# A change to a kernel

A Trainium2 kernel in raw Bass. Each change is traced through the code before it is run; then its result is given, and at the end why.

## The inputs

The reference program's inputs, by name, type and shape:

~~~text
x: float32 [16, 256, 256]
cond_256: float32 [16, 64]
cond_64: float32 [16, 64]
mask_SxS_bk1: bool [256, 256]
L0_cond_input_basis: float32 [64, 256]
L0_cond_mode_to_rank: float32 [64, 64]
L0_cond_output_basis: float32 [64, 256]
L1_cond_Wq: float32 [256, 256]
L1_cond_Wk: float32 [256, 256]
L1_cond_Wv: float32 [256, 256]
L1_cond_Wo: float32 [256, 256]
L1_cond_g1w: float32 [256, 64]
L1_cond_g1b: float32 [256]
L1_cond_b1w: float32 [256, 64]
L1_cond_b1b: float32 [256]
L1_cond_g2w: float32 [256, 64]
L1_cond_g2b: float32 [256]
L1_cond_b2w: float32 [256, 64]
L1_cond_b2b: float32 [256]
L1_cond_gate_w: float32 [1024, 256]
L1_cond_hid_w: float32 [1024, 256]
L1_cond_out_w: float32 [256, 1024]
L2_cond_Wqkv: float32 [768, 256]
L2_cond_bqkv: float32 [768]
L2_cond_Wout: float32 [256, 256]
L2_cond_bout: float32 [256]
L2_cond_Wc1: float32 [256, 320]
L2_cond_bc1: float32 [256]
L2_cond_Wc2: float32 [16, 256]
L2_cond_bc2: float32 [16]
L2_cond_We1: float32 [256, 64]
L2_cond_be1: float32 [256]
L2_cond_We2: float32 [256, 256]
L2_cond_be2: float32 [256]
L2_cond_ln_g: float32 [256]
L2_cond_ln_b: float32 [256]
L3_cond_Wq: float32 [256, 256]
L3_cond_Wk: float32 [256, 256]
L3_cond_Wv: float32 [256, 256]
L3_cond_Wo: float32 [256, 256]
L3_cond_rms_scale: float32 [256]
L3_cond_Wc: float32 [512, 64]
L3_cond_bc: float32 [512]
~~~

## The kernel

This version passes the check below. Parts that the changes do not touch are left out, as marked.

~~~python
from contextlib import ExitStack
import numpy as np
import concourse.bass as bass
from concourse import mybir
F32 = mybir.dt.float32
F32R = mybir.dt.float32r
BF16 = mybir.dt.bfloat16
ALU = mybir.AluOpType
ACT = mybir.ActivationFunctionType
AX = mybir.AxisListType.X
P = 128
NBATCH, S, D = 16, 256, 256
H, HD = 16, 16
TC, DC = S // P, D // P
C = 64
HC = C // 2
CA = C + 1
FF = 1024
FC = FF // P
HG = 4
NG = H // HG
HW = 32
PBUF = 8
LAYERS = (1, 2, 3)
FI = 0.3 * 0.7
BIG = -1e30
SHIFT = 96
SCORE_ROWS, SHIFTED_ROWS = SHIFT, SHIFT + 2
G1, B1, G2, B2, C1, SPEC, RANK, FIELD, SILU = 0, 2, 4, 6, 8, 10, 11, 12, 14
NV = 15
class Event:
    def __init__(self, sem, per):
        self.sem, self.per = sem, per
    def at(self, b, k):
        return b * self.per + k
class Ring:
    def __init__(self, sem, banks, readers):
        self.banks, self.readers, self.uses = banks, readers, list(readers)
        self.full = Event(sem, len(readers))
    def bank(self, use):
        return self.banks[self.uses.index(use) % len(self.banks)]
    def wait_filled(self, eng, b, use):
        eng.wait_ge(self.full.sem, self.full.at(b, self.uses.index(use) + 1))
        return self.bank(use)
    def wait_free(self, pe, b, use):
        u, n = self.uses.index(use), len(self.banks)
        if u >= n:
            event, k = self.readers[self.uses[u - n]]
            pe.wait_ge(event.sem, event.at(b, k))
        else:
            event, _ = self.readers[self.uses[u::n][-1]]
            pe.wait_ge(event.sem, event.at(b, 0))
        return self.bank(use)
def order_of(layer):
    out = []
    def add(side, what, first=0, end=None):
        out.extend((side, what, n) for n in range(first, first + 1 if end is None else end))
    maxima_here = 11 if layer == 1 else H
    maxima_after = {h: 1 for h in range(H - maxima_here, H)} if layer == 1 else {h: 1 + (h == 9) for h in range(1, H)}
    head = lambda *steps: [("head", *step) for step in steps]
    between = {1: {1: head(["cond"]), 4: head(["squares"]), 7: head(["xn"]), 9: head(["xT"]), 11: [("next", "load")]},
               2: {0: head(["stage"]), 3: [("middle", "coh2")], 6: head(["xT"]), 10: head(["q"]), 12: head(["split", 0])},
               3: {0: [("tail", "resid")] + head(["stage"]), 5: [("back", "mod")], 6: head(["xT"]), 10: head(["q"]),
                   12: head(["split", 0])}}[layer]
    add("back", "vectors")
    maxima = 0
    for h in range(H):
        add("back", "probs", h)
        for step in between.get(h, ()):
            add(*step)
        if h % HG == 1 and h > HG:
            add("back", "pv", h // HG - 1)
        add("middle", "smax", maxima, maxima + maxima_after.get(h, 0))
        maxima += maxima_after.get(h, 0)
    assert maxima == maxima_here
    add("back", "pv", NG - 1)
    if layer == 1:
        add("head", "q")
        add("head", "split", 0)
        add("back", "tok")
        add("head", "k")
        add("head", "split", 1)
        add("back", "oT")
        add("head", "v")
        add("back", "wo")
    else:
        add("middle", "max")
        add("head", "k")
        add("head", "split", 1)
        add("back", "tok")
        if layer == 2:
            add("back", "sumv")
        add("head", "v")
        add("back", "oT")
        if layer == 2:
            add("head", "coh1")
        add("back", "wo")
    if layer == 1:
        add("middle", "smax", maxima_here, H - 3)
        add("next", "spec")
        add("middle", "smax", H - 3)
        add("back", "yn")
        add("middle", "smax", H - 2)
        add("next", "rank")
        add("middle", "smax", H - 1)
        add("back", "yT")
        add("middle", "max")
        add("back", "ffn", 0, FC)
        add("back", "down")
    else:
        add("next", "load")
    return out
def cond_resid_kernel(nc, ins, out):
    with ExitStack() as ctx:
        def sb(name, shape, dt=F32):
            return ctx.enter_context(nc.sbuf_tensor(name, shape, dt))
        def sem(name):
            return ctx.enter_context(nc.semaphore(name))
        banks = [ctx.enter_context(nc.psum_tensor(f"bank{i}", [P, 512], F32)) for i in range(8)]
        o_bank = banks[6:8]
        probs = sb("probs", [P, PBUF, TC, S])
        probs_flat = probs[:, :, :, :].rearrange("p h t s -> p (h t s)")
        class Carver:
            def __init__(self, flat):
                self.flat, self.at = flat, 0
            def __call__(self, shape):
                size = int(np.prod(shape[1:]))
                piece = self.flat[0:shape[0], self.at:self.at + size]
                self.at += size
                if len(shape) == 2:
                    return piece
                names = [f"d{i}" for i in range(len(shape) - 1)]
                return piece.rearrange(f"p ({' '.join(names)}) -> p {' '.join(names)}", **dict(zip(names, shape[1:])))
# ... lines 134 to 148 left out
        w_basis = sb("w_basis", [P, DC, C])
        w_outb = sb("w_outb", [C, D])
        w_gate, w_hid = sb("w_gate", [P, DC, FF]), sb("w_hid", [P, DC, FF])
        wqkvo = {1: sb("wqkvo1", [P, 4, DC, D])}
        for n, over in ((2, w_gate), (3, w_hid)):
            wqkvo[n] = over[:, :, :].rearrange("p a (b d) -> p (a b) d", d=D).rearrange("p (m c) d -> p m c d", c=DC)
        w_down = sb("w_down", [P, FC, D])
        w_c1 = sb("w_c1", [P, DC, D])
        w_c2 = sb("w_c2", [P, DC, H])
        bqk = sb("bqk", [P, 4])
        bv_rows, bout_rows = sb("bv_rows", [P, D]), sb("bout_rows", [P, D])
        bc2_rows = sb("bc2_rows", [P, H])
        w_mod = sb("w_mod", [CA, 2 * D])
        rms_rows = sb("rms_rows", [P, D])
# ... lines 163 to 171 left out
        vp = [sb(f"vp{i}", [P, TC, H, HW]) for i in range(2)]
        coh = [sb(f"coh{i}", [P, TC, H]) for i in range(2)]
        cur_f, cur_b = sb("cur_f", [P, NV]), sb("cur_b", [P, NV])
# ... lines 175 to 177 left out
        xt = sb("xt", [P, DC, S])
        qk = sb("qk", [P, 4, S])
        qk_hi, qk_lo = sb("qk_hi", [P, 4, S], F32R), sb("qk_lo", [P, 4, S], F32R)
        rowmax = sb("rowmax", [P, TC, H])
        nm_hi, nm_lo = sb("nm_hi", [H, S], F32R), sb("nm_lo", [H, S], F32R)
        rz = sb("rz", [P, TC, H])
        on = sb("on", [P, TC, D])
        ot = sb("ot", [P, DC, S])
# ... lines 186 to 209 left out
        s_ld0, s_ld = sem("s_ld0"), {n: sem(f"s_ld{n}") for n in LAYERS}
        s_memset = sem("s_memset")
        s_vch, s_pe0, s_act0, s_pool0 = sem("s_vch"), sem("s_pe0"), sem("s_act0"), sem("s_pool0")
        s_setup = sem("s_setup")
        def ev(name, per):
            return Event(sem(name), per)
# ... lines 216 to 219 left out
        th_ok, act1_ok, hm_ok = ev("th_ok", FC), ev("act1_ok", FC), ev("hm_ok", FC)
        c1_ok, zz_ok, ez_ok, coh_ok = ev("c1_ok", DC), ev("zz_ok", 1), ev("ez_ok", 1), ev("coh_ok", 3)
        sumv_ok = ev("sumv_ok", 1)
        rz_coh, on_field, attn2_ok = ev("rz_coh", 1), ev("on_field", TC), ev("attn2_ok", 1)
        rz_some, attn3_ok, sq3, ms3, inv3 = ev("rz_some", 1), ev("attn3_ok", 1), ev("sq3", TC), ev("ms3", 1), ev("inv3", 1)
        mod_full = ev("mod_full", 1)
        mod_l_ok, mod_ok, mod_sum, stored = ev("mod_l_ok", 1), ev("mod_ok", 2), ev("mod_sum", 3), ev("stored", 16)
        class Layer:
            def __init__(self, n):
                self.n = n
                self.cur_f, self.cur_b = ev(f"cur_f{n}", 1), ev(f"cur_b{n}", 1)
                self.staged, self.xt = ev(f"staged{n}", 1), ev(f"xt{n}", DC)
                self.q, self.k, self.vp = ev(f"q{n}", 1), ev(f"k{n}", 1), ev(f"vp{n}", 1)
                self.qk_hi, self.qk_lo, self.stacked = ev(f"qk_hi{n}", 2), ev(f"qk_lo{n}", 2), ev(f"stacked{n}", 16 * 6)
                self.rowmax, self.nm, self.shifted = ev(f"rowmax{n}", H), ev(f"nm{n}", 2), ev(f"shifted{n}", 32)
                self.probs, self.pv, self.o_raw = ev(f"probs{n}", H), ev(f"pv{n}", NG), ev(f"o_raw{n}", 2)
                self.rz, self.on, self.ot, self.x_new = ev(f"rz{n}", TC), ev(f"on{n}", TC), ev(f"ot{n}", 1), ev(f"x_new{n}", 1)
                head = {"spec": (h_spec_ok, 1), "rank": (h_rank_ok, 1), "cond": (x1_ok, 1)} if n == 1 else {}
                head |= {"xT": (self.xt, DC), "q": (self.q, 1), "k": (self.k, 1), "v": (self.vp, 1)}
                if n == 2:
                    head |= {"coh1": (c1_ok, DC), "coh2": (zz_ok, 1)}
                self.head = Ring(sem(f"head_full{n}"), banks[0:2], head)
                middle = {f"s{h}": (self.rowmax, h + 1) for h in range(H)} | {"max": (self.nm, 2)}
                self.middle = Ring(sem(f"middle_full{n}"), banks[2:4], middle)
                back = {f"p{h}": (self.probs, h + 1) for h in range(H)}
                back |= {"tok0": (self.on, 1), "tok1": (self.on, 2), "oT": (self.ot, 1)}
                back |= {"wo": ((y_ok, attn2_ok, attn3_ok)[n - 1], 1)}
                if n == 1:
                    back |= {"yT": (yt_ok, DC)} | {f"ffn{f}": (hm_ok, f + 1) for f in range(FC)} | {"down": (self.x_new, 1)}
                self.back = Ring(sem(f"back_full{n}"), banks[4:6], back)
        lay = {n: Layer(n) for n in LAYERS}
        L3 = lay[3]
        def run_layer(eng, L, step):
            order = order_of(L.n)
            def phase(b, par, *sides):
                for side, what, n in order:
                    if side in sides:
                        ahead = ("tail", "back", "middle", "head", "next").index(side) - 1
                        step(what, n, b + ahead, (par + ahead) % 2)
            phase(-3, 1, "next")
            phase(-2, 0, "head", "next")
            phase(-1, 1, "middle", "head", "next")
            phase(0, 0, "back", "middle", "head", "next")
            phase(1, 1, "tail", "back", "middle", "head", "next")
            with eng.Fori(1, NBATCH // 2 - 2) as j:
                phase(2 * j, 0, "tail", "back", "middle", "head", "next")
                phase(2 * j + 1, 1, "tail", "back", "middle", "head", "next")
            phase(NBATCH - 4, 0, "tail", "back", "middle", "head", "next")
            phase(NBATCH - 3, 1, "tail", "back", "middle", "head")
            phase(NBATCH - 2, 0, "tail", "back", "middle")
            phase(NBATCH - 1, 1, "tail", "back")
            phase(NBATCH, 0, "tail")
        def layer_gate(eng, n):
            if n == 1:
                eng.wait_ge(s_setup, 1)
            else:
                eng.wait_ge(lay[n - 1].x_new.sem, NBATCH)
            eng.wait_ge(s_ld[n], 16 * len(loads[n]))
        def rows(name, n):
            return ins[name].rearrange("(a d) -> a d", a=1).to_broadcast([n, ins[name].shape[0]])
        loads0 = [(ident, "ident"), (raw, "raw"), (raw_t, "raw_t"), (raw_t2, "raw_t2"), (below, "below"), (cond_a, "cond_a"),
                  (cond_w, "cond_w"), (we1, "we1"), (we2, "we2"), (be2, "be2"), (ln_gb, "ln_gb"), (pe_t, "pe_t"),
                  (w_basis, "w_basis"), (w_outb, "w_outb"), (mask_q, "mask_q"), (mask_k, "mask_k"),
                  (bqk, "bqk")]
        loads = {
            1: [(wqkvo[1], "wqkvo1"), (w_gate, "w_gate"), (w_hid, "w_hid"), (w_down, "w_down")],
            2: [(wqkvo[2], "wqkvo2"), (w_c1, "w_c1"), (w_c2, "w_c2"), (bv_rows, "bv"), (bout_rows, "bout"), (bc2_rows, "bc2")],
            3: [(wqkvo[3], "wqkvo3"), (w_mod, "w_mod"), (rms_rows, "rms")],
        }
        mark = {}
        block = ctx.enter_context(nc.Block())
        @block.vector
        def _(dve):
            count = [0]
            def link(a):
                count[0] += 1
                a.then_inc(s_vch, 1)
                dve.wait_ge(s_vch, count[0])
# ... lines 298 to 322 left out
            def eliminate(name):
                link(dve.tensor_copy(gj[:, HC:C], ident[0:HC, 0:HC]))
                for j in range(HC - 1):
                    link(dve.stream_shuffle(gj_row[:], gj[:], mask=[j] * 32))
                    link(dve.reciprocal(gj_c[:, 0:1], gj_row[:, j:j + 1]))
                    link(dve.scalar_tensor_tensor(gj_c[:, 1:2], gj[:, j:j + 1], gj_c[:, 0:1], below[:, j:j + 1], ALU.mult, ALU.mult))
                    link(dve.scalar_tensor_tensor(gj[:], gj_row[:], gj_c[:, 1:2], gj[:], ALU.mult, ALU.add))
                link(dve.tensor_tensor(gj_row[:, 0:HC], gj[:, 0:HC], ident[0:HC, 0:HC], ALU.mult))
                link(dve.tensor_reduce(gj_c[:, 2:3], gj_row[:, 0:HC], AX, ALU.add))
                mark[name] = count[0]
# ... lines 333 to 380 left out
            link(dve.tensor_copy(cvec[:, FIELD:FIELD + TC, :], banks[7][:, 0:TC * NBATCH].rearrange("p (t b) -> p t b", t=TC)))
            dve.wait_ge(s_memset, 19)
            dve.tensor_copy(fs[:, 0:1], fs[:, 1:2]).then_inc(s_setup, 1)
            for n in LAYERS:
                L = lay[n]
                hd, md, bk = L.head, L.middle, L.back
                def step(what, k, b, par):
                    if what == "load":
                        dve.wait_ge(L.xt.sem, L.xt.at(b, 0))
                        if n == 2:
                            dve.wait_ge(c1_ok.sem, c1_ok.at(b, 0))
                        dve.tensor_scalar(cur_f[:], cvec[:, :, b], 1.0, None, ALU.mult).then_inc(L.cur_f.sem, 1)
                    if what == "vectors":
                        if n == 1:
# ... lines 395 to 401 left out
                    if what == "xn":
                        dve.wait_ge(inv1.sem, inv1.at(b, 1))
                        for t in range(TC):
                            dve.tensor_scalar(xn[:, t, :], xres[:, b, t, :], stat[:, 2, t:t + 1], None, ALU.mult).then_inc(xn_ok.sem, 1)
                    if what == "stage":
                        dve.wait_ge(L.xt.sem, L.xt.at(b, 0))
                        dve.tensor_scalar(xn[:], xres[:, b, :, :], 1.0, None, ALU.mult).then_inc(L.staged.sem, 1)
                    if what == "k":
                        dve.wait_ge(L.qk_lo.sem, L.qk_lo.at(b, 0))
                        bank = hd.wait_filled(dve, b, "k")
                        if n == 2:
# ... lines 413 to 417 left out
                    if what == "split":
                        part = slice(DC * k, DC * (k + 1))
                        stands = (L.q, L.k)[k]
                        dve.wait_ge(stands.sem, stands.at(b, 1))
                        if k == 0:
                            dve.wait_ge(L.stacked.sem, L.stacked.at(b, 0))
                        elif not (isinstance(b, int) and b < 2):
                            dve.wait_ge(L.pv.sem, L.pv.at(b - 1, 0))
                        dve.tensor_copy(qk_hi[:, part, :], qk[:, part, :]).then_inc(L.qk_hi.sem, 1)
                    if what == "v" and n == 2:
                        if not (isinstance(b, int) and b < 2):
                            dve.wait_ge(L.pv.sem, L.pv.at(b - 1, 0))
                        bank = hd.wait_filled(dve, b, "v")
                        for t in range(TC):
                            a = dve.tensor_tensor(vp[par][:, t, :, 0:HD], bank[:, t * D:(t + 1) * D].rearrange("p (h d) -> p h d", h=H),
                                                  bv_rows[:, :].rearrange("p (h d) -> p h d", h=H), ALU.add)
                        a.then_inc(L.vp.sem, 1)
                    if what == "coh2":
                        bank = hd.wait_filled(dve, b, "coh2")
# ... lines 437 to 522 left out
                        dve.wait_ge(inv3.sem, inv3.at(b, 1))
                        for t in range(TC):
                            dve.scalar_tensor_tensor(y[:, t, :], y[:, t, :], statb[:, 2, t:t + 1], mod_a[:], ALU.mult, ALU.mult).then_inc(mod_sum.sem, 1)
                layer_gate(dve, n)
                run_layer(dve, L, step)
        @block.sync
        def _(sp):
            for tile, name in loads0:
                sp.dma_start(tile[:], ins[name]).then_inc(s_ld0, 16)
            sp.wait_ge(s_memset, 5)
            sp.dma_start(cvec[0:C, SPEC, :], ins["cond_a"][0:C, :]).then_inc(s_ld0, 16)
            sp.dma_start(cvec[0:C, RANK, :], ins["cond_64t"]).then_inc(s_ld0, 16)
            def load_layer(n):
                for tile, name in loads[n]:
                    src = ins[name]
                    if len(src.shape) == 1:
                        src = rows(name, P)
                    sp.dma_start(tile[:], src).then_inc(s_ld[n], 16)
            load_layer(1)
            for n in LAYERS:
                L = lay[n]
                if n == 2:
                    sp.wait_ge(lay[1].x_new.sem, NBATCH)
                    load_layer(2)
                    load_layer(3)
                def step(what, k, b, par):
                    if what == "load" and n == 1:
                        sp.wait_ge(x1_ok.sem, x1_ok.at(b, 0))
                        sp.wait_ge(s_memset, 1)
                        sp.dma_start(x_in[:], ins["x"][b].rearrange("(t p) d -> p t d", p=P)).then_inc(x_loaded.sem, 16)
                        sp.dma_start(xt_in[:], ins["x_t"][b]).then_inc(x_loaded.sem, 16)
                    if what == "split" and k == 1:
                        def stack(dst, part, first, row):
                            sp.dma_start(dst[HD * row:HD * (row + 1), :, :].bitcast(F32),
                                         part[:, first:first + DC, :].bitcast(F32)).then_inc(L.stacked.sem, 16)
                        sp.wait_ge(L.qk_hi.sem, L.qk_hi.at(b, 2))
                        stack(qs[par], qk_hi, 0, 0)
                        stack(qs[par], qk_hi, 0, 2)
                        stack(ks[par], qk_hi, DC, 0)
                        stack(ks[par], qk_hi, DC, 1)
                        sp.wait_ge(L.qk_lo.sem, L.qk_lo.at(b, 2))
                        stack(qs[par], qk_lo, 0, 1)
                        stack(ks[par], qk_lo, DC, 2)
                    if what == "max":
                        sp.wait_ge(L.nm.sem, L.nm.at(b, 2))
                        for r, part in enumerate((nm_hi, nm_lo)):
                            sp.dma_start(qs[par][SHIFT + r:SHIFT + r + 1, :, :].bitcast(F32),
                                         part[:, :].bitcast(F32)).then_inc(L.shifted.sem, 16)
                    if what == "resid":
                        sp.wait_ge(L3.x_new.sem, L3.x_new.at(b, 1))
                        sp.wait_ge(s_setup, 1)
                        sp.dma_start(out[b].rearrange("(t p) d -> p t d", p=P), xres[:, b, :, :]).then_inc(stored.sem, 16)
                run_layer(sp, L, step)
            sp.wait_ge(stored.sem, 16 * NBATCH)
        @block.gpsimd
        def _(pool):
            clears = [(ones[:], 1.0), (half[:], -0.5), (guard[:], 1e-6), (cvec[:], 0.0), (cvec[C:CA, SILU, :], 1.0)]
            for i in range(2):
                clears += [(qs[i][32:64, :, :].bitcast(F32), 0.0), (qs[i][64:96, :, :].bitcast(F32), 0.0),
                           (ks[i][32:64, :, :].bitcast(F32), 0.0), (ks[i][64:96, :, :].bitcast(F32), 0.0),
                           (ks[i][96:98, :, :].bitcast(F32), 1.0), (vp[i][:, :, :, HD:HW], 0.0), (vp[i][:, :, :, HD:HD + 1], 1.0)]
            assert len(clears) == 19
            for k, (tile, value) in enumerate(clears):
                if k:
                    pool.wait_ge(s_memset, k)
                pool.memset(tile, value).then_inc(s_memset, 1)
            pool.wait_ge(s_memset, len(clears))
            pool.wait_ge(s_vch, mark["var"])
            pool.tensor_tensor(fs[:, 3:4], fs[:, 2:3], half[0:NBATCH, 0:1], ALU.pow).then_inc(s_pool0, 1)
            for name in ("A", "C"):
                pool.wait_ge(s_vch, mark[name])
                pool.tensor_tensor(gj_c[:, 3:4], gj_c[:, 2:3], half[0:HC, 0:1], ALU.pow).then_inc(s_pool0, 1)
            for n in LAYERS:
                L = lay[n]
                def step(what, k, b, par):
                    if what == "squares":
                        rsqrt(b, stat, sq1, ms1, inv1)
                    if what == "split":
                        part = slice(DC * k, DC * (k + 1))
                        pool.wait_ge(L.qk_hi.sem, L.qk_hi.at(b, k + 1))
                        if k == 0:
                            pool.wait_ge(L.stacked.sem, L.stacked.at(b, 0))
                        pool.tensor_tensor(qk_lo[:, part, :], qk[:, part, :], qk_hi[:, part, :], ALU.subtract).then_inc(L.qk_lo.sem, 1)
                    if what == "yn":
                        rsqrt(b, statb, sq2, ms2, inv2)
                        pool.tensor_tensor(xres[:, b, :, :], xres[:, b, :, :], y[:], ALU.add).then_inc(xy_ok.sem, 1)
                    if what == "wo" and n == 2:
                        pool.wait_ge(attn2_ok.sem, attn2_ok.at(b, 1))
                        pool.tensor_tensor(xres[:, b, :, :], xres[:, b, :, :], y[:], ALU.add).then_inc(L.x_new.sem, 1)
                    if what == "resid":
                        pool.wait_ge(mod_sum.sem, mod_sum.at(b, 2))
                        pool.tensor_tensor(y[:], y[:], mod_s[:, :].rearrange("p (a d) -> p a d", a=1).to_broadcast([P, TC, D]), ALU.add)\
                            .then_inc(mod_sum.sem, 1)
                        pool.wait_ge(mod_sum.sem, mod_sum.at(b, 3))
                        pool.tensor_tensor(xres[:, b, :, :], xres[:, b, :, :], y[:], ALU.add).then_inc(L.x_new.sem, 1)
                    if what == "wo" and n == 3:
                        rsqrt(b, statb, sq3, ms3, inv3)
                    if what == "vectors" and n == 3:
                        pool.wait_ge(mod_ok.sem, mod_ok.at(b, 0))
                        pool.wait_ge(L.cur_b.sem, L.cur_b.at(b, 1))
                        pool.tensor_tensor(mod_l[:], ones[0:CA, :], cur_b[0:CA, SILU:SILU + 1].to_broadcast([CA, P]), ALU.mult).then_inc(mod_l_ok.sem, 1)
                def rsqrt(b, st, sq, ms, inv):
                    pool.wait_ge(sq.sem, sq.at(b, TC))
                    pool.tensor_tensor(st[:, 1, :], st[:, 0, :], guard[:], ALU.add).then_inc(ms.sem, 1)
                    pool.wait_ge(ms.sem, ms.at(b, 1))
                    pool.tensor_tensor(st[:, 2, :], st[:, 1, :], half[:], ALU.pow).then_inc(inv.sem, 1)
                layer_gate(pool, n)
                run_layer(pool, L, step)
        @block.scalar
        def _(act):
            act.wait_ge(s_ld0, 16 * (len(loads0) + 2))
            act.activation(th_c[:], cond_a[0:C, :], ACT.Tanh, scale=0.5).then_inc(s_act0, 1)
            act.wait_ge(s_vch, mark["E"])
            act.activation(fld[:, 2, :], banks[6][0:NBATCH, 0:S], ACT.Exp, bias=fs[:, 5:6],
                           accum_out=fs[:, 6:7]).then_inc(s_act0, 1)
            for n in LAYERS:
                L = lay[n]
                hd, md, bk = L.head, L.middle, L.back
                def step(what, k, b, par):
# ... lines 642 to 670 left out
                            a = act.activation(qk[:, 0:DC, :], bank[:, :].rearrange("p (c s) -> p c s", c=DC), ACT.Copy, scale=HD ** -0.5)
                        a.then_inc(L.q.sem, 1)
                    if what == "v" and n != 2:
                        if not (isinstance(b, int) and b < 2):
                            act.wait_ge(L.pv.sem, L.pv.at(b - 1, 0))
                        bank = hd.wait_filled(act, b, "v")
                        act.copy(vp[par][:, :, :, 0:HD], bank[:, :].rearrange("p (t h d) -> p t h d", t=TC, h=H)).then_inc(L.vp.sem, 1)
                    if what == "coh1":
                        bank = hd.wait_filled(act, b, "coh1")
# ... lines 680 to 705 left out
                    if what == "yT":
                        bank = bk.wait_filled(act, b, "yT")
                        for c in range(DC):
                            act.activation(yt[:, c, :], bank[:, c * S:(c + 1) * S], ACT.Identity, scale=cur_b[:, G2 + c:G2 + c + 1],
                                           bias=cur_b[:, B2 + c:B2 + c + 1]).then_inc(yt_ok.sem, 1)
                    if what == "ffn":
                        bank = bk.wait_filled(act, b, f"ffn{k}")
                        act.wait_ge(act1_ok.sem, act1_ok.at(b, max(k - 1, 0)))
                        act.activation(th[:, k % 2, :], bank[:, 0:S], ACT.Tanh, scale=0.5).then_inc(th_ok.sem, 1)
                layer_gate(act, n)
                run_layer(act, L, step)
        @block.tensor
        def _(pe):
            pe.wait_ge(s_ld0, 16 * (len(loads0) + 2))
            for v in range(10):
                pe.matmul(banks[4][:, v * NBATCH:(v + 1) * NBATCH], cond_w[:, v, :], cond_a[:], start=True, stop=True)
# ... lines 722 to 753 left out
            for t in range(TC):
                m = pe.transpose(banks[7][:, t * NBATCH:(t + 1) * NBATCH], fld[:, 1, t * P:(t + 1) * P], ident[0:NBATCH, 0:NBATCH])
            m.then_inc(s_pe0, 1)
            for n in LAYERS:
                L = lay[n]
                hd, md, bk = L.head, L.middle, L.back
                w = wqkvo[n]
                def outputs_first(bank, weights, acts):
                    for c in range(DC):
                        for i in range(DC):
                            m = pe.matmul(bank[:, c * S:(c + 1) * S], weights[:, i, c * P:(c + 1) * P], acts[:, i, :],
                                          start=(i == 0), stop=(i == DC - 1))
                    return m
                def tokens_first(bank, acts, weights, n_in=DC, width=D):
                    for t in range(TC):
                        for i in range(n_in):
                            m = pe.matmul(bank[:, t * width:(t + 1) * width], acts[:, i, t * P:(t + 1) * P], weights[:, i, :],
                                          start=(i == 0), stop=(i == n_in - 1))
                    return m
                def transposes(bank, src):
                    for c in range(DC):
                        for t in range(TC):
                            m = pe.transpose(bank[:, c * S + t * P:c * S + (t + 1) * P], src[:, t, c * P:(c + 1) * P], ident[:])
                    return m
                def step(what, k, b, par):
# ... lines 779 to 794 left out
                    if what == "xT":
                        if n == 1:
                            pe.wait_ge(xn_ok.sem, xn_ok.at(b, 2))
                        else:
                            pe.wait_ge(L.staged.sem, L.staged.at(b, 1))
                        hd.wait_free(pe, b, "xT")
                        transposes(hd.bank("xT"), xn).then_inc(hd.full.sem, 1)
                    if what in ("q", "k"):
                        pe.wait_ge(L.xt.sem, L.xt.at(b, 2))
                        hd.wait_free(pe, b, what)
                        outputs_first(hd.bank(what), w[:, "qk".index(what)], xt).then_inc(hd.full.sem, 1)
                    if what == "v":
                        hd.wait_free(pe, b, "v")
                        tokens_first(hd.bank("v"), xt, w[:, 2]).then_inc(hd.full.sem, 1)
                    if what == "coh1":
                        hd.wait_free(pe, b, "coh1")
# ... lines 811 to 824 left out
                    if what == "max":
                        pe.wait_ge(L.rowmax.sem, L.rowmax.at(b, H))
                        md.wait_free(pe, b, "max")
                        for t in range(TC):
                            m = pe.transpose(md.bank("max")[0:H, t * P:(t + 1) * P], rowmax[:, t, :], ident[:])
                        m.then_inc(md.full.sem, 1)
                    if what == "probs":
                        if k == 0:
                            pe.wait_ge(L.shifted.sem, L.shifted.at(b, 32))
                        bk.wait_free(pe, b, f"p{k}")
                        bank = bk.bank(f"p{k}")
                        for c in range(TC):
                            m = pe.matmul(bank[:, c * S:(c + 1) * S], ks[par][0:SHIFTED_ROWS, k, c * P:(c + 1) * P], qs[par][0:SHIFTED_ROWS, k, :],
# ... lines 838 to 866 left out
                    if what == "oT":
                        done = on_field if n == 2 else L.on
                        pe.wait_ge(done.sem, done.at(b, TC))
                        bk.wait_free(pe, b, "oT")
                        transposes(bk.bank("oT"), on).then_inc(bk.full.sem, 1)
                    if what == "wo":
                        pe.wait_ge(L.ot.sem, L.ot.at(b, 1))
                        bk.wait_free(pe, b, "wo")
                        tokens_first(bk.bank("wo"), ot, w[:, 3]).then_inc(bk.full.sem, 1)
                    if what == "yT":
                        pe.wait_ge(yn_ok.sem, yn_ok.at(b, 2))
                        bk.wait_free(pe, b, "yT")
                        transposes(bk.bank("yT"), yn).then_inc(bk.full.sem, 1)
                    if what == "ffn":
                        if k == 0:
# ... lines 882 to 888 left out
                    if what == "down":
                        bk.wait_free(pe, b, "down")
                        for f in range(FC):
                            if f == FC - 1:
                                pe.wait_ge(hm_ok.sem, hm_ok.at(b, FC))
                            for t in range(TC):
                                m = pe.matmul(bk.bank("down")[:, t * D:(t + 1) * D], hm[:, f, t * P:(t + 1) * P], w_down[:, f, :],
                                              start=(f == 0 and t == 0), stop=(f == FC - 1 and t == TC - 1))
                        m.then_inc(bk.full.sem, 1)
                    if what == "mod":
                        pe.wait_ge(mod_l_ok.sem, mod_l_ok.at(b, 1))
                        pe.wait_ge(L.o_raw.sem, L.o_raw.at(b, 0))
                        pe.matmul(o_bank[1][:, :], mod_l[:], w_mod[:], start=True, stop=True).then_inc(mod_full.sem, 1)
                layer_gate(pe, n)
                run_layer(pe, L, step)
def chunked(a):
    return np.ascontiguousarray(a.reshape(-1, P, a.shape[1]).transpose(1, 0, 2))
def by_dim(a):
    return np.moveaxis(a.reshape(*a.shape[:-1], H // DC, DC, HD), -3, -1).reshape(a.shape)
def position_table():
    pos = np.arange(S, dtype=np.float32)
    inv = np.float32(10000.0) ** np.repeat(np.arange(0, D, 2, dtype=np.float32) / np.float32(D), 2)
    return np.sin(pos[:, None] / inv[None, :]).astype(np.float32)
# ... lines 912 to 943 left out
def kernel(**inputs):
# ... lines 945 to 947 left out
    arrays, ins = {}, {}
    for name, a in layouts({k: np.asarray(a) for k, a in inputs.items()}).items():
        a = np.ascontiguousarray(a)
        arrays[f"in_{name}"] = a
        ins[name] = nc.dram_tensor(f"in_{name}", a.shape, mybir.dt.from_np(a.dtype), kind="ExternalInput").ap()
    out = nc.dram_tensor("out", (NBATCH, S, D), F32, kind="ExternalOutput").ap()
# ... lines 954 to 957 left out
~~~

## The check

Each version is built for the chip and then run in the instruction-level simulator with its race detector on. The run must end, and the outputs must be finite and agree with the reference within bounds. A version can fail by a data race, a semaphore race, a deadlock, NaN or inf, wrong values, a read of memory that it has not written, or a refusal by the build. The simulator fills memory that was never written with NaN and refuses most reads of bytes that still belong to an earlier tile. The race detector takes semaphore waits and drains, with what follows from them, as order. Queue order serves between TensorE's matmuls and transposes, except in the row-tile case below; on another engine it does not order a compute instruction's write after an earlier compute instruction's read, whatever the distance. It also counts as data races, when nothing orders them, two engines on one PSUM bank and 32-partition quadrant, reads included; two matmuls from different row tiles of one tiling mode into one bank and quadrant; and two Pool instructions in which different Q7 cores both read or both write the same 16 partitions, the cores being counted from each operand's start partition. A wait on an engine's compute instruction covers its earlier compute instructions. Most reads of SBUF or PSUM bytes last written under another tensor's name are refused, padding included.

## Change 1, to the kernel above

~~~diff
--- before.py
+++ after.py
@@ -22,6 +22,8 @@
 HW = 32
 PBUF = 8
 LAYERS = (1, 2, 3)
+AHEAD = {"tail": -1, "back": 0, "middle": 1, "head": 2, "next": 3}
+FIRST_ALONE, LAST_ALONE = 2, NBATCH - 4
 FI = 0.3 * 0.7
 BIG = -1e30
 SHIFT = 96
@@ -29,10 +31,12 @@
 G1, B1, G2, B2, C1, SPEC, RANK, FIELD, SILU = 0, 2, 4, 6, 8, 10, 11, 12, 14
 NV = 15
 class Event:
-    def __init__(self, sem, per):
-        self.sem, self.per = sem, per
+    def __init__(self, sem, per, base=0):
+        self.sem, self.per, self.base = sem, per, base
     def at(self, b, k):
-        return b * self.per + k
+        return b * self.per + (k + self.base)
+    def after(self, batches):
+        return Event(self.sem, self.per, self.base + batches * self.per)
 class Ring:
     def __init__(self, sem, banks, readers):
         self.banks, self.readers, self.uses = banks, readers, list(readers)
@@ -110,6 +114,24 @@
     else:
         add("next", "load")
     return out
+def merged(ending, starting):
+    whole = order_of(starting[0][0]) if starting else []
+    anchors = [("probs", h) for h in range(H)] + [("pv", g) for g in range(NG)] + [("tok", 0), ("oT", 0), ("wo", 0)]
+    have = [(what, k) for _, what, k, _ in ending]
+    if not all(a in have for a in anchors):
+        return ending + starting
+    after, rest = {}, list(starting)
+    last = None
+    for side, what, k in whole:
+        if side == "back" and (what, k) in anchors:
+            last = (what, k)
+        elif rest and rest[0][1:3] == (what, k):
+            after.setdefault(last, []).append(rest.pop(0))
+    assert not rest
+    out = after.get(None, [])
+    for step in ending:
+        out = out + [step] + after.get(step[1:3], [])
+    return out
 def cond_resid_kernel(nc, ins, out):
     with ExitStack() as ctx:
         def sb(name, shape, dt=F32):
@@ -149,9 +171,10 @@
         w_basis = sb("w_basis", [P, DC, C])
         w_outb = sb("w_outb", [C, D])
         w_gate, w_hid = sb("w_gate", [P, DC, FF]), sb("w_hid", [P, DC, FF])
-        wqkvo = {1: sb("wqkvo1", [P, 4, DC, D])}
-        for n, over in ((2, w_gate), (3, w_hid)):
-            wqkvo[n] = over[:, :, :].rearrange("p a (b d) -> p (a b) d", d=D).rearrange("p (m c) d -> p m c d", c=DC)
+        wqkvo1 = sb("wqkvo1", [P, 4, DC, D])
+        wqkvo3 = w_hid[:, :, :].rearrange("p a (b d) -> p (a b) d", d=D).rearrange("p (m c) d -> p m c d", c=DC)
+        wqkv = {1: wqkvo1, 2: wqkvo1, 3: wqkvo3}
+        w_out = {1: wqkvo1[:, 3], 2: w_gate[:, :, 0:D], 3: wqkvo3[:, 3]}
         w_down = sb("w_down", [P, FC, D])
         w_c1 = sb("w_c1", [P, DC, D])
         w_c2 = sb("w_c2", [P, DC, H])
@@ -225,15 +248,15 @@
         mod_full = ev("mod_full", 1)
         mod_l_ok, mod_ok, mod_sum, stored = ev("mod_l_ok", 1), ev("mod_ok", 2), ev("mod_sum", 3), ev("stored", 16)
         class Layer:
-            def __init__(self, n):
+            PER_BATCH = {"cur_f": 1, "cur_b": 1, "staged": 1, "xt": DC, "q": 1, "k": 1, "vp": 1, "qk_hi": 2, "qk_lo": 2,
+                         "stacked": 16 * 6, "rowmax": H, "nm": 2, "shifted": 32, "probs": H, "pv": NG, "o_raw": 2,
+                         "rz": TC, "on": TC, "ot": 1, "x_new": 1}
+            def __init__(self, n, before):
                 self.n = n
-                self.cur_f, self.cur_b = ev(f"cur_f{n}", 1), ev(f"cur_b{n}", 1)
-                self.staged, self.xt = ev(f"staged{n}", 1), ev(f"xt{n}", DC)
-                self.q, self.k, self.vp = ev(f"q{n}", 1), ev(f"k{n}", 1), ev(f"vp{n}", 1)
-                self.qk_hi, self.qk_lo, self.stacked = ev(f"qk_hi{n}", 2), ev(f"qk_lo{n}", 2), ev(f"stacked{n}", 16 * 6)
-                self.rowmax, self.nm, self.shifted = ev(f"rowmax{n}", H), ev(f"nm{n}", 2), ev(f"shifted{n}", 32)
-                self.probs, self.pv, self.o_raw = ev(f"probs{n}", H), ev(f"pv{n}", NG), ev(f"o_raw{n}", 2)
-                self.rz, self.on, self.ot, self.x_new = ev(f"rz{n}", TC), ev(f"on{n}", TC), ev(f"ot{n}", 1), ev(f"x_new{n}", 1)
+                for name, per in self.PER_BATCH.items():
+                    self.__dict__[name] = before.__dict__[name].after(NBATCH) if before else ev(name, per)
+                if n == 2:
+                    self.staged = before.staged
                 head = {"spec": (h_spec_ok, 1), "rank": (h_rank_ok, 1), "cond": (x1_ok, 1)} if n == 1 else {}
                 head |= {"xT": (self.xt, DC), "q": (self.q, 1), "k": (self.k, 1), "v": (self.vp, 1)}
                 if n == 2:
@@ -247,45 +270,39 @@
                 if n == 1:
                     back |= {"yT": (yt_ok, DC)} | {f"ffn{f}": (hm_ok, f + 1) for f in range(FC)} | {"down": (self.x_new, 1)}
                 self.back = Ring(sem(f"back_full{n}"), banks[4:6], back)
-        lay = {n: Layer(n) for n in LAYERS}
+        lay = {}
+        for n in LAYERS:
+            lay[n] = Layer(n, lay.get(n - 1))
         L3 = lay[3]
-        def run_layer(eng, L, step):
-            order = order_of(L.n)
-            def phase(b, par, *sides):
-                for side, what, n in order:
-                    if side in sides:
-                        ahead = ("tail", "back", "middle", "head", "next").index(side) - 1
-                        step(what, n, b + ahead, (par + ahead) % 2)
-            phase(-3, 1, "next")
-            phase(-2, 0, "head", "next")
-            phase(-1, 1, "middle", "head", "next")
-            phase(0, 0, "back", "middle", "head", "next")
-            phase(1, 1, "tail", "back", "middle", "head", "next")
-            with eng.Fori(1, NBATCH // 2 - 2) as j:
-                phase(2 * j, 0, "tail", "back", "middle", "head", "next")
-                phase(2 * j + 1, 1, "tail", "back", "middle", "head", "next")
-            phase(NBATCH - 4, 0, "tail", "back", "middle", "head", "next")
-            phase(NBATCH - 3, 1, "tail", "back", "middle", "head")
-            phase(NBATCH - 2, 0, "tail", "back", "middle")
-            phase(NBATCH - 1, 1, "tail", "back")
-            phase(NBATCH, 0, "tail")
-        def layer_gate(eng, n):
-            if n == 1:
-                eng.wait_ge(s_setup, 1)
-            else:
-                eng.wait_ge(lay[n - 1].x_new.sem, NBATCH)
-            eng.wait_ge(s_ld[n], 16 * len(loads[n]))
+        def run_layers(eng, steps_of):
+            steps = {n: steps_of(n) for n in LAYERS}
+            def phase(n, b):
+                return [(n, what, k, b + AHEAD[side]) for side, what, k in order_of(n) if 0 <= b + AHEAD[side] < NBATCH]
+            def run(phase_steps):
+                for n, what, k, b in phase_steps:
+                    steps[n](what, k, b, b % 2)
+            for n in LAYERS:
+                for b in range(-3 if n == 1 else LAST_ALONE - NBATCH, FIRST_ALONE):
+                    run(merged(phase(n - 1, b + NBATCH), phase(n, b)) if n > 1 and b <= 1 else phase(n, b))
+                with eng.Fori(FIRST_ALONE // 2, LAST_ALONE // 2) as j:
+                    for par in range(2):
+                        for side, what, k in order_of(n):
+                            steps[n](what, k, 2 * j + (par + AHEAD[side]), (par + AHEAD[side]) % 2)
+                if n == LAYERS[-1]:
+                    for b in range(LAST_ALONE, NBATCH + 2):
+                        run(phase(n, b))
         def rows(name, n):
             return ins[name].rearrange("(a d) -> a d", a=1).to_broadcast([n, ins[name].shape[0]])
         loads0 = [(ident, "ident"), (raw, "raw"), (raw_t, "raw_t"), (raw_t2, "raw_t2"), (below, "below"), (cond_a, "cond_a"),
                   (cond_w, "cond_w"), (we1, "we1"), (we2, "we2"), (be2, "be2"), (ln_gb, "ln_gb"), (pe_t, "pe_t"),
                   (w_basis, "w_basis"), (w_outb, "w_outb"), (mask_q, "mask_q"), (mask_k, "mask_k"),
                   (bqk, "bqk")]
-        loads = {
-            1: [(wqkvo[1], "wqkvo1"), (w_gate, "w_gate"), (w_hid, "w_hid"), (w_down, "w_down")],
-            2: [(wqkvo[2], "wqkvo2"), (w_c1, "w_c1"), (w_c2, "w_c2"), (bv_rows, "bv"), (bout_rows, "bout"), (bc2_rows, "bc2")],
-            3: [(wqkvo[3], "wqkvo3"), (w_mod, "w_mod"), (rms_rows, "rms")],
-        }
+        loads1 = [(wqkvo1, "wqkvo1"), (w_gate, "w_gate"), (w_hid, "w_hid"), (w_down, "w_down"),
+                  (w_c1, "w_c1"), (w_c2, "w_c2"), (bv_rows, "bv"), (bout_rows, "bout"), (bc2_rows, "bc2"),
+                  (w_mod, "w_mod"), (rms_rows, "rms")]
+        def start_layers(eng):
+            eng.wait_ge(s_setup, 1)
+            eng.wait_ge(s_ld[1], 16 * len(loads1))
         mark = {}
         block = ctx.enter_context(nc.Block())
         @block.vector
@@ -381,11 +398,11 @@
             link(dve.tensor_copy(cvec[:, FIELD:FIELD + TC, :], banks[7][:, 0:TC * NBATCH].rearrange("p (t b) -> p t b", t=TC)))
             dve.wait_ge(s_memset, 19)
             dve.tensor_copy(fs[:, 0:1], fs[:, 1:2]).then_inc(s_setup, 1)
-            for n in LAYERS:
+            def steps_of(n):
                 L = lay[n]
                 hd, md, bk = L.head, L.middle, L.back
                 def step(what, k, b, par):
-                    if what == "load":
+                    if what == "load" and n != 3:
                         dve.wait_ge(L.xt.sem, L.xt.at(b, 0))
                         if n == 2:
                             dve.wait_ge(c1_ok.sem, c1_ok.at(b, 0))
@@ -405,6 +422,7 @@
                             dve.tensor_scalar(xn[:, t, :], xres[:, b, t, :], stat[:, 2, t:t + 1], None, ALU.mult).then_inc(xn_ok.sem, 1)
                     if what == "stage":
                         dve.wait_ge(L.xt.sem, L.xt.at(b, 0))
+                        dve.wait_ge(L.x_new.sem, lay[n - 1].x_new.at(b, 1))
                         dve.tensor_scalar(xn[:], xres[:, b, :, :], 1.0, None, ALU.mult).then_inc(L.staged.sem, 1)
                     if what == "k":
                         dve.wait_ge(L.qk_lo.sem, L.qk_lo.at(b, 0))
@@ -421,11 +439,11 @@
                         dve.wait_ge(stands.sem, stands.at(b, 1))
                         if k == 0:
                             dve.wait_ge(L.stacked.sem, L.stacked.at(b, 0))
-                        elif not (isinstance(b, int) and b < 2):
+                        elif not (isinstance(b, int) and b < 2 and n == 1):
                             dve.wait_ge(L.pv.sem, L.pv.at(b - 1, 0))
                         dve.tensor_copy(qk_hi[:, part, :], qk[:, part, :]).then_inc(L.qk_hi.sem, 1)
                     if what == "v" and n == 2:
-                        if not (isinstance(b, int) and b < 2):
+                        if not (isinstance(b, int) and b < 2 and n == 1):
                             dve.wait_ge(L.pv.sem, L.pv.at(b - 1, 0))
                         bank = hd.wait_filled(dve, b, "v")
                         for t in range(TC):
@@ -523,8 +541,9 @@
                         dve.wait_ge(inv3.sem, inv3.at(b, 1))
                         for t in range(TC):
                             dve.scalar_tensor_tensor(y[:, t, :], y[:, t, :], statb[:, 2, t:t + 1], mod_a[:], ALU.mult, ALU.mult).then_inc(mod_sum.sem, 1)
-                layer_gate(dve, n)
-                run_layer(dve, L, step)
+                return step
+            start_layers(dve)
+            run_layers(dve, steps_of)
         @block.sync
         def _(sp):
             for tile, name in loads0:
@@ -532,20 +551,21 @@
             sp.wait_ge(s_memset, 5)
             sp.dma_start(cvec[0:C, SPEC, :], ins["cond_a"][0:C, :]).then_inc(s_ld0, 16)
             sp.dma_start(cvec[0:C, RANK, :], ins["cond_64t"]).then_inc(s_ld0, 16)
-            def load_layer(n):
-                for tile, name in loads[n]:
-                    src = ins[name]
-                    if len(src.shape) == 1:
-                        src = rows(name, P)
-                    sp.dma_start(tile[:], src).then_inc(s_ld[n], 16)
-            load_layer(1)
-            for n in LAYERS:
+            for tile, name in loads1:
+                src = ins[name]
+                if len(src.shape) == 1:
+                    src = rows(name, P)
+                sp.dma_start(tile[:], src).then_inc(s_ld[1], 16)
+            def steps_of(n):
                 L = lay[n]
-                if n == 2:
-                    sp.wait_ge(lay[1].x_new.sem, NBATCH)
-                    load_layer(2)
-                    load_layer(3)
                 def step(what, k, b, par):
+                    if what == "load" and n == 2 and isinstance(b, int) and b == 0:
+                        sp.wait_ge(L.vp.sem, L.vp.at(0, 0))
+                        sp.dma_start(wqkvo1[:, 0:3], ins["wqkvo2"][:, 0:3]).then_inc(s_ld[2], 16)
+                    if what == "vectors" and n == 2 and isinstance(b, int) and b == 0:
+                        sp.wait_ge(hm_ok.sem, hm_ok.at(NBATCH, 0))
+                        sp.dma_start(w_out[2], ins["wqkvo2"][:, 3]).then_inc(s_ld[3], 16)
+                        sp.dma_start(wqkvo3, ins["wqkvo3"]).then_inc(s_ld[3], 16)
                     if what == "load" and n == 1:
                         sp.wait_ge(x1_ok.sem, x1_ok.at(b, 0))
                         sp.wait_ge(s_memset, 1)
@@ -572,7 +592,8 @@
                         sp.wait_ge(L3.x_new.sem, L3.x_new.at(b, 1))
                         sp.wait_ge(s_setup, 1)
                         sp.dma_start(out[b].rearrange("(t p) d -> p t d", p=P), xres[:, b, :, :]).then_inc(stored.sem, 16)
-                run_layer(sp, L, step)
+                return step
+            run_layers(sp, steps_of)
             sp.wait_ge(stored.sem, 16 * NBATCH)
         @block.gpsimd
         def _(pool):
@@ -592,7 +613,7 @@
             for name in ("A", "C"):
                 pool.wait_ge(s_vch, mark[name])
                 pool.tensor_tensor(gj_c[:, 3:4], gj_c[:, 2:3], half[0:HC, 0:1], ALU.pow).then_inc(s_pool0, 1)
-            for n in LAYERS:
+            def steps_of(n):
                 L = lay[n]
                 def step(what, k, b, par):
                     if what == "squares":
@@ -626,8 +647,9 @@
                     pool.tensor_tensor(st[:, 1, :], st[:, 0, :], guard[:], ALU.add).then_inc(ms.sem, 1)
                     pool.wait_ge(ms.sem, ms.at(b, 1))
                     pool.tensor_tensor(st[:, 2, :], st[:, 1, :], half[:], ALU.pow).then_inc(inv.sem, 1)
-                layer_gate(pool, n)
-                run_layer(pool, L, step)
+                return step
+            start_layers(pool)
+            run_layers(pool, steps_of)
         @block.scalar
         def _(act):
             act.wait_ge(s_ld0, 16 * (len(loads0) + 2))
@@ -635,7 +657,7 @@
             act.wait_ge(s_vch, mark["E"])
             act.activation(fld[:, 2, :], banks[6][0:NBATCH, 0:S], ACT.Exp, bias=fs[:, 5:6],
                            accum_out=fs[:, 6:7]).then_inc(s_act0, 1)
-            for n in LAYERS:
+            def steps_of(n):
                 L = lay[n]
                 hd, md, bk = L.head, L.middle, L.back
                 def step(what, k, b, par):
@@ -671,8 +693,10 @@
                             a = act.activation(qk[:, 0:DC, :], bank[:, :].rearrange("p (c s) -> p c s", c=DC), ACT.Copy, scale=HD ** -0.5)
                         a.then_inc(L.q.sem, 1)
                     if what == "v" and n != 2:
-                        if not (isinstance(b, int) and b < 2):
+                        if not (isinstance(b, int) and b < 2 and n == 1):
                             act.wait_ge(L.pv.sem, L.pv.at(b - 1, 0))
+                        if n == 3 and isinstance(b, int) and b < 2:
+                            act.wait_ge(sumv_ok.sem, sumv_ok.at(NBATCH - 2 + b, 1))
                         bank = hd.wait_filled(act, b, "v")
                         act.copy(vp[par][:, :, :, 0:HD], bank[:, :].rearrange("p (t h d) -> p t h d", t=TC, h=H)).then_inc(L.vp.sem, 1)
                     if what == "coh1":
@@ -712,8 +736,9 @@
                         bank = bk.wait_filled(act, b, f"ffn{k}")
                         act.wait_ge(act1_ok.sem, act1_ok.at(b, max(k - 1, 0)))
                         act.activation(th[:, k % 2, :], bank[:, 0:S], ACT.Tanh, scale=0.5).then_inc(th_ok.sem, 1)
-                layer_gate(act, n)
-                run_layer(act, L, step)
+                return step
+            start_layers(act)
+            run_layers(act, steps_of)
         @block.tensor
         def _(pe):
             pe.wait_ge(s_ld0, 16 * (len(loads0) + 2))
@@ -754,10 +779,10 @@
             for t in range(TC):
                 m = pe.transpose(banks[7][:, t * NBATCH:(t + 1) * NBATCH], fld[:, 1, t * P:(t + 1) * P], ident[0:NBATCH, 0:NBATCH])
             m.then_inc(s_pe0, 1)
-            for n in LAYERS:
+            def steps_of(n):
                 L = lay[n]
                 hd, md, bk = L.head, L.middle, L.back
-                w = wqkvo[n]
+                w = wqkv[n]
                 def outputs_first(bank, weights, acts):
                     for c in range(DC):
                         for i in range(DC):
@@ -797,10 +822,17 @@
                             pe.wait_ge(xn_ok.sem, xn_ok.at(b, 2))
                         else:
                             pe.wait_ge(L.staged.sem, L.staged.at(b, 1))
+                        if n > 1 and isinstance(b, int) and b == 0:
+                            pe.wait_ge(L.k.sem, L.k.at(0, 0))
+                            pe.wait_ge(L.vp.sem, L.vp.at(0, 0))
+                            if n == 3:
+                                pe.wait_ge(zz_ok.sem, zz_ok.at(NBATCH, 0))
                         hd.wait_free(pe, b, "xT")
                         transposes(hd.bank("xT"), xn).then_inc(hd.full.sem, 1)
                     if what in ("q", "k"):
                         pe.wait_ge(L.xt.sem, L.xt.at(b, 2))
+                        if n == 2 and isinstance(b, int) and b == 0:
+                            pe.wait_ge(s_ld[2], 16)
                         hd.wait_free(pe, b, what)
                         outputs_first(hd.bank(what), w[:, "qk".index(what)], xt).then_inc(hd.full.sem, 1)
                     if what == "v":
@@ -831,6 +863,11 @@
                     if what == "probs":
                         if k == 0:
                             pe.wait_ge(L.shifted.sem, L.shifted.at(b, 32))
+                        if n > 1 and isinstance(b, int) and b == 0 and k < 2:
+                            if n == 2:
+                                pe.wait_ge(L.x_new.sem, L.x_new.at(0, 0))
+                            else:
+                                pe.wait_ge(attn2_ok.sem, attn2_ok.at(NBATCH, 0))
                         bk.wait_free(pe, b, f"p{k}")
                         bank = bk.bank(f"p{k}")
                         for c in range(TC):
@@ -871,8 +908,10 @@
                         transposes(bk.bank("oT"), on).then_inc(bk.full.sem, 1)
                     if what == "wo":
                         pe.wait_ge(L.ot.sem, L.ot.at(b, 1))
+                        if n == 2 and isinstance(b, int) and b == 0:
+                            pe.wait_ge(s_ld[3], 32)
                         bk.wait_free(pe, b, "wo")
-                        tokens_first(bk.bank("wo"), ot, w[:, 3]).then_inc(bk.full.sem, 1)
+                        tokens_first(bk.bank("wo"), ot, w_out[n]).then_inc(bk.full.sem, 1)
                     if what == "yT":
                         pe.wait_ge(yn_ok.sem, yn_ok.at(b, 2))
                         bk.wait_free(pe, b, "yT")
@@ -899,8 +938,9 @@
                         pe.wait_ge(mod_l_ok.sem, mod_l_ok.at(b, 1))
                         pe.wait_ge(L.o_raw.sem, L.o_raw.at(b, 0))
                         pe.matmul(o_bank[1][:, :], mod_l[:], w_mod[:], start=True, stop=True).then_inc(mod_full.sem, 1)
-                layer_gate(pe, n)
-                run_layer(pe, L, step)
+                return step
+            start_layers(pe)
+            run_layers(pe, steps_of)
 def chunked(a):
     return np.ascontiguousarray(a.reshape(-1, P, a.shape[1]).transpose(1, 0, 2))
 def by_dim(a):
~~~

### Trace

**Step 1. The hunks.**
- `AHEAD`, `FIRST_ALONE` = 2, `LAST_ALONE` = 12: phase constants.
- `Event` gains `base` and `after`: wait values shift.
- `merged`: interleaves one layer's last phases with the next layer's first.
- `wqkv`, `w_out`: layer 2 q/k/v weights move into `wqkvo1`, its output weights into `w_gate[:, :, 0:D]`; layer 3 stays over `w_hid`.
- `Layer`: the semaphores in `PER_BATCH` are shared by the layers. Rings keep their own `*_full{n}`.
- `run_layers` replaces `run_layer`; `layer_gate` goes, `start_layers` comes.
- `loads1`: 11 loads on `s_ld[1]`.
- DVE: no `load` for layer 3; `stage` waits on `x_new`; guards narrow to `n == 1`.
- SP: three late weight loads on `s_ld[2]` and `s_ld[3]`.
- ACT: `v` guard, `sumv_ok` wait.
- PE: waits at `xT`, `q`/`k`, `probs`, `wo`; new weight views.

**Step 2. Phases.** Layer 1 runs b = -3..1, then `Fori(1, 6)` gives 2..11. Layer 2 starts with b = -4..1 beside layer 1 phases 12..17. At b = -4 `starting` is empty, since next would be -1. At -3 only `load` 0 starts; at -2 head 0 and next 1; at -1 middle 0, head 1, next 2. At b = 0 the ending list is empty (batch 15 was back in phase 15, layer 1 has no tail), so `return ending + starting` serves. Layer 3 ends with 12..17, with tail 15 in phase 16. Each batch occurs once per side. Parity: a loop tail at par 0 gives (-1) % 2 = 1 for batch 2j-1. It agrees.

**Step 3. Does `merged` lose or reorder steps?** It walks `whole` and pops `rest[0]` in the same order; `assert not rest` closes loss. While b < 0 no back step starts, so skipping anchors loses nothing. Each engine uses the same list, so their orders agree.

**Step 4. Counting bases.** `xt` has 2 per batch: layer 2 batch 0 waits `at(0, 2)` = 34, after 32 from layer 1. `staged` has no layer 1 increment; `self.staged = before.staged` gives base 0 in layer 2, and layer 3 gets 16. That closes. `cur_f` is not incremented in layer 3, but nothing follows it. Does layer 2 increment `cur_b` 16 times, as the pool's wait for 33 in layer 3 needs? The body of `vectors` is partly left out, and so are the `rz` and `on` writers. This stays open, with no contrary line.

**Step 5. Shared semaphores with different incrementers.** `vp` is raised by ACT, then DVE, then ACT. The first layer 2 `v` follows PE's `L.vp.at(0, 0)` = 16 at `xT`; layer 3's follows 32. `x_new` reaches 16 before PE issues layer 2 `probs` 0, and the first pool increment depends on that matmul through `attn2_ok`. DMA completions are unordered on a queue, as the Trainium skill's "DMA: Bandwidth & Descriptors" says. `stacked`: layer 2 `split` 0 waits 1536 before making new data. `shifted`: PE waits 512 at layer 1 `probs` 0 of batch 15, before the layer 2 `smax` that leads to the next pair of DMAs. No mixing shows.

**Step 6. Head banks.** Layer 1 has seven uses: `v` is last on bank 0 and `k` on bank 1. Layer 2 `xT` in its ring would wait only `c1_ok` ≥ 0. The added waits for `k` 16 and `vp` 16 cover both banks, and also PE's last reads of `xt`. Layer 2's last users are `coh1` on bank 0 and `coh2` on bank 1; layer 3 `xT` waits `zz_ok` = 16. `coh2` of batch 15 comes after `probs` 3 and `xT` after `probs` 6 in that phase, so the wait is reachable. `coh2` needs `coh1` of the same batch, so c1 readers have ended provided the chain in the omitted steps is the usual one.

**Step 7. Middle and back banks.** Middle uses are the same in all layers: `s0` waits `nm`, `s1` waits `rowmax`, at shifted totals 32 and 256. Back in layer 1 has 30 uses: `ffn7` at 28 on bank 4, `down` at 29 on bank 5. Layer 2 `p0` alone would wait `ot` 16, too weak, and `p1` `attn2_ok` 0. The added `x_new` ≥ 16 covers `down`, which itself waited `hm_ok` 128. Layer 3: `oT` is covered by `ot` 32, `wo` by `attn2_ok` 16. All are evacuations, so no two engines meet on a bank there.

**Step 8. Weight loads.** SP at layer 2 `load` 0 (phase 13's end) waits `vp` 16. ACT's last evacuation implies PE's q, k and v of batch 15 have finished. The DMA writes `wqkvo1[:, 0:3]`, [128, 3, 2, 256]; slice 3 stays for layer 1 `wo` 14 and 15. PE waits `s_ld[2]` 16 before `q`; `k` and `v` follow. At layer 2 `vectors` 0 SP waits `hm_ok` 128, so every reader of `w_gate` and `w_hid` is done. Two DMAs make 32, and PE waits 32 at `wo` 0, before any layer 3 use. The full total is awaited. `w_gate[:, :, 0:D]` is [128, 2, 256], equal to `ins["wqkvo2"][:, 3]`. `loads1` gives 176, which `start_layers` waits for.

**Step 9. `qs`, `ks`, `vp` reuse.** Layer 2 batch 0 uses parity 0, last held by layer 1 batch 14. `pv.at(-1, 0)` = 64 - 4 = 60, exactly batches 0..14. `split` 1 is placed after `pv` 3, so the wait is met. Batch 1 waits 64. Layer 3 `v` 0 also waits `sumv_ok` 15, which is batch 14's reader on parity 0; batch 1 waits 16.

**Step 10. Can that `sumv_ok` wait deadlock?** In layer 3's order `v` follows `tok`, so the merge puts `v` before layer 2's `sumv`. PE's `v` matmul needs no `sumv`, so PE goes on to `sumv`. If ACT itself raised `sumv_ok` it would block; the incrementing line is left out. The name is that of a PE product outside any ring, and nothing printed in ACT handles `sumv`. It stays a risk, not a finding.

**Step 11. `stage`, `cur_f`, `xn`.** Layer 2 `stage` 0 waits `xt` 32, so layer 1's transposes of `xn` are done, and `x_new` ≥ 1 for `xres[:, 0]`. Layer 3 waits 17 + b. Layer 2 `load` 0 waits `xt` 32; `load` 1 waits `c1_ok` 2, whose `coh1` 0 lies before `wo` in the same phase. Layer 3 without `load` keeps layer 2's `cur_f` safe; its printed consumers use `cur_b`.

**Step 12. `y` at the layer 2 to 3 seam.** Pool reads `y` for batch 15, then does layer 3 `vectors` 0, raising `mod_l_ok`; PE `mod` waits for it, and layer 3's modulation work follows. A wait on a pool instruction covers its earlier ones, so the pool read is ordered before anything that follows `mod_full`. The `attn3` writer's own wait is left out.

**Step 13. Weighing.** No printed line yields a fault. The riskiest new access is the DMA over `wqkvo1[:, 0:3]` while layer 1 is still running, closed by `sp.wait_ge(L.vp.sem, L.vp.at(0, 0))` and PE's `s_ld[2]` wait. Next come the back banks, closed by the `x_new` wait at `probs`. What remains is hidden: who raises `sumv_ok`, whether `cur_b` and `rz` count in every layer, and possible aliases among layer-local buffers. A failure there would most likely be a hang or a data race. The forecast is a pass.

Verdict before the run: it passes the check (chance of passing: 77 in 100).

### Result

The version passed the check.

## Why change 1 passed

A near version failed with a data race:

~~~text
RaceCondition: Single-core race (core 0)
WRITE(vp0) without proper synchronization with prior op READ(vp0) which is PE instruction #5188, but this WRITE is only synchronized with PE instructions through #5187.
Prior Instruction I-11243 :  PE Matmult wait:S[o_raw]>=61 out=[dt.float32@bank6_set:[[512, 128], [1, 256]]] in=[dt.float32@vp0_set:[[1024, 128], [32, 16], [1, 16]], dt.float32@ones_set:[[128, 128], [1, 128]]] start_tensor_calc=True stop_tensor_calc=False tile_size=(128, 128) tile_position=(0, 0) 
Current Instruction I-6512 : ACT TensorCopy wait:S[head_full3]>=4 out=[dt.float32@vp0_set:[[1024, 128], [32, 32], [1, 16]]] in=[dt.float32@bank1_set:[[512, 128], [1, 512]]]  update:S[vp]++1
~~~

From that version to this one:

~~~diff
--- before.py
+++ after.py
@@ -696,4 +696,6 @@
                         if not (isinstance(b, int) and b < 2 and n == 1):
                             act.wait_ge(L.pv.sem, L.pv.at(b - 1, 0))
+                        if n == 3 and isinstance(b, int) and b < 2:
+                            act.wait_ge(sumv_ok.sem, sumv_ok.at(NBATCH - 2 + b, 1))
                         bank = hd.wait_filled(act, b, "v")
                         act.copy(vp[par][:, :, :, 0:HD], bank[:, :].rearrange("p (t h d) -> p t h d", t=TC, h=H)).then_inc(L.vp.sem, 1)
~~~

The easiest place to break is layer 3's first write of `vp[0]`, now issued while layer 2 still runs. Layer 3's `v` waits `L.pv.at(b - 1, 0)`: 128 - 4 = 124 for batch 0, so layer 2's `pv` work through batch 14 is done. But `sumv` also reads `vp`, and `merged` places layer 3's `v` after `tok`, hence ahead of layer 2's `sumv` in PE's stream. Waiting for the `v` bank therefore covers nothing of that `sumv`.

The near version shows this. ACT's copy waits `head_full3` >= 4, the fourth head use of batch 0, and reaches PE only through #5187. PE #5188 reads `vp0` and `ones` and waits `o_raw` >= 61 = 32 + 28 + 1, batch 14 of layer 2: the `sumv` matmul, likely, as its code is left out. The added wait `sumv_ok.at(NBATCH - 2 + b, 1)` asks for 15 for batch 0 and 16 for batch 1, one for each parity.

Before change 1, `layer_gate` held ACT until layer 2's `x_new` reached 16. Inside layer 2, `sumv` precedes `v` in PE's order. The deciding rule is the checker's, seen in the message: a write must be ordered by waits after the earlier read on another engine. The Trainium skill also calls unsynced access a real hazard. Chip behaviour is not run.

The trace in hindsight. The forecast was right. One detail of step 8 is false: `merged` puts layer 2's `load` 0 right after layer 1's `wo` of batch 13, ahead of that phase's `yn`, `yT`, `ffn` and `down`, not at phase 13's end. The weight DMA may so start earlier than the step says; its wait for `vp` 16 and its write of only `wqkvo1[:, 0:3]` keep the conclusion. Steps 9 and 10 decided the case: they named `sumv` of batch 14 as the reader on parity 0, gave the values 15 and 16, and found `v` merged ahead of `sumv`. They did not state that `pv` at 124 leaves that reader uncovered, and step 13 ranked the weight DMA as riskier. Steps 4, 6, 10 and 12 rested partly on left-out lines: the `cur_b`, `rz` and `on` writers, the readers of `c1`, the increment of `sumv_ok`, and the `attn3` writer's wait. The pass settles for the simulator that ACT's `sumv_ok` wait does not hang and that the hidden counts and seams hold.

To carry over. When the phases of two layers are interleaved, list every reader of each reused buffer, and check where the merged order puts the new write's producer relative to the last old reader. A wait on one reader, here `pv`, does not cover a later one such as `sumv`.
